# Mixture-of-experts page pipeline: one packed expert code per row, code words loaded per group, a third hidden buffer, and a longer lag before the down product

A Trainium2 kernel in raw Bass, reviewed for correctness before it was run.

## The reference

~~~python
import numpy as np
import jax
import jax.numpy as jnp
def _softmax(x, axis=-1):
    return jax.nn.softmax(x, axis=axis)
def _gelu(x):
    return jax.nn.gelu(x, approximate=True)
def _silu(x):
    return jax.nn.silu(x)
def _sigmoid(x):
    return jax.nn.sigmoid(x)
def _layernorm(x, axis=-1, eps=1e-05):
    m = jnp.mean(x, axis=axis, keepdims=True)
    v = jnp.var(x, axis=axis, keepdims=True)
    return (x - m) / jnp.sqrt(v + eps)
def _scatter_add(tgt, idx, src, axis=0):
    return tgt.at[idx].add(src)
def _segment_sum(src, seg, n):
    return jax.ops.segment_sum(src, seg, n)
kernel_name = 'mk_metaformer_d1_conv_nchw256_r4_e692e5'
def setup_inputs(seed: int=0):
    np.random.seed(seed)
    _w = jnp.asarray
    def _rec_inputs():
        import jax
        import jax.numpy as jnp
        _gk = jax.random.key(seed)
        x = -0.0003929 + 0.9999 * jax.random.normal(jax.random.fold_in(_gk, 1), (16, 64, 32, 32), jnp.float32)
        return x
    x = _rec_inputs()
    def _L0_conv_setup():
        import jax, jax.numpy as jnp
        import numpy as np
        @jax.custom_vjp
        def bsign(x):
            return jnp.sign(x)
        def _bsign_fwd(x):
            return (jnp.sign(x), x)
        def _bsign_bwd(x, g):
            return (g * (jnp.abs(x) <= 1.0).astype(g.dtype),)
        bsign.defvjp(_bsign_fwd, _bsign_bwd)
        def _conv(x, w):
            return jax.lax.conv_general_dilated(x, w, window_strides=(1, 1), padding='VALID', dimension_numbers=('NCHW', 'OIHW', 'NCHW'))
        def _bn(x, gamma, beta, mean, var, eps=1e-05):
            inv = gamma * jax.lax.rsqrt(var + eps)
            return x * inv[None, :, None, None] + (beta - mean * inv)[None, :, None, None]
        def _pad(x):
            return jnp.pad(x, ((0, 0), (0, 0), (0, 1), (1, 1)))
        key = jax.random.key(seed)
        k0, k1, k2 = jax.random.split(key, 3)
        B, C, H, W = (16, 64, 32, 32)
        x = jax.random.normal(k0, (B, C, H, W), jnp.float32)
        w1 = jax.random.normal(k1, (C, C, 2, 3), jnp.float32) * 0.05
        w2 = jax.random.normal(k2, (C, C, 2, 3), jnp.float32) * 0.05
        ones = jnp.ones((C,), jnp.float32)
        zeros = jnp.zeros((C,), jnp.float32)
        return dict(x=x, w1=w1, gamma1=ones, beta1=zeros, mean1=zeros, var1=ones, w2=w2, gamma2=ones, beta2=zeros, mean2=zeros, var2=ones)
    _L0_conv_all = _L0_conv_setup()
    _L0_conv_in = {k: v for k, v in _L0_conv_all.items() if k in ('w1', 'gamma1', 'beta1', 'mean1', 'var1', 'w2', 'gamma2', 'beta2', 'mean2', 'var2')}
    del _L0_conv_all
    def _L0_ffn_setup():
        import jax, jax.numpy as jnp
        import numpy as np
        D_MODEL = 64
        N_EXPERTS = 16
        HIDDEN = 128
        SCALE = 0.02
        key = jax.random.key(seed)
        ks = jax.random.split(key, 5)
        x = jax.random.normal(ks[0], (4, 2048, D_MODEL), dtype=jnp.float32)
        gate_w = jax.random.normal(ks[1], (D_MODEL, N_EXPERTS), dtype=jnp.float32) * SCALE
        gate_b = jnp.zeros((N_EXPERTS,), dtype=jnp.float32)
        w1 = jax.random.normal(ks[2], (N_EXPERTS, D_MODEL, HIDDEN), dtype=jnp.float32) * SCALE
        w2 = jax.random.normal(ks[3], (N_EXPERTS, D_MODEL, HIDDEN), dtype=jnp.float32) * SCALE
        w3 = jax.random.normal(ks[4], (N_EXPERTS, HIDDEN, D_MODEL), dtype=jnp.float32) * SCALE
        return {'x': x, 'gate_w': gate_w, 'gate_b': gate_b, 'w1': w1, 'w2': w2, 'w3': w3}
    _L0_ffn_all = _L0_ffn_setup()
    _L0_ffn_in = {k: v for k, v in _L0_ffn_all.items() if k in ('gate_w', 'gate_b', 'w1', 'w2', 'w3')}
    del _L0_ffn_all
    return {'x': x, 'L0_conv_w1': _L0_conv_in['w1'], 'L0_conv_gamma1': _L0_conv_in['gamma1'], 'L0_conv_beta1': _L0_conv_in['beta1'], 'L0_conv_mean1': _L0_conv_in['mean1'], 'L0_conv_var1': _L0_conv_in['var1'], 'L0_conv_w2': _L0_conv_in['w2'], 'L0_conv_gamma2': _L0_conv_in['gamma2'], 'L0_conv_beta2': _L0_conv_in['beta2'], 'L0_conv_mean2': _L0_conv_in['mean2'], 'L0_conv_var2': _L0_conv_in['var2'], 'L0_ffn_gate_w': _L0_ffn_in['gate_w'], 'L0_ffn_gate_b': _L0_ffn_in['gate_b'], 'L0_ffn_w1': _L0_ffn_in['w1'], 'L0_ffn_w2': _L0_ffn_in['w2'], 'L0_ffn_w3': _L0_ffn_in['w3']}
def reference(x, L0_conv_w1, L0_conv_gamma1, L0_conv_beta1, L0_conv_mean1, L0_conv_var1, L0_conv_w2, L0_conv_gamma2, L0_conv_beta2, L0_conv_mean2, L0_conv_var2, L0_ffn_gate_w, L0_ffn_gate_b, L0_ffn_w1, L0_ffn_w2, L0_ffn_w3):
    import jax
    import jax.numpy as jnp
    def _L0_conv_ref(x, w1, gamma1, beta1, mean1, var1, w2, gamma2, beta2, mean2, var2):
        import jax, jax.numpy as jnp
        import numpy as np
        @jax.custom_vjp
        def bsign(x):
            return jnp.sign(x)
        def _bsign_fwd(x):
            return (jnp.sign(x), x)
        def _bsign_bwd(x, g):
            return (g * (jnp.abs(x) <= 1.0).astype(g.dtype),)
        bsign.defvjp(_bsign_fwd, _bsign_bwd)
        def _conv(x, w):
            return jax.lax.conv_general_dilated(x, w, window_strides=(1, 1), padding='VALID', dimension_numbers=('NCHW', 'OIHW', 'NCHW'))
        def _bn(x, gamma, beta, mean, var, eps=1e-05):
            inv = gamma * jax.lax.rsqrt(var + eps)
            return x * inv[None, :, None, None] + (beta - mean * inv)[None, :, None, None]
        def _pad(x):
            return jnp.pad(x, ((0, 0), (0, 0), (0, 1), (1, 1)))
        out = _pad(x)
        out = _conv(bsign(out), bsign(w1))
        out = jax.nn.relu(_bn(out, gamma1, beta1, mean1, var1))
        out = _pad(out)
        out = _conv(bsign(out), bsign(w2))
        out = _bn(out, gamma2, beta2, mean2, var2) + x
        return jax.nn.relu(out)
    def _L0_ffn_ref(x, gate_w, gate_b, w1, w2, w3):
        import jax, jax.numpy as jnp
        import numpy as np
        D_MODEL = 64
        N_EXPERTS = 16
        HIDDEN = 128
        SCALE = 0.02
        n_experts = w1.shape[0]
        logits = jnp.einsum('bsd,de->bse', x, gate_w) + gate_b
        probs = jax.nn.softmax(logits, axis=-1)
        top_probs, top_idx = jax.lax.top_k(probs, 2)
        top_probs = top_probs / jnp.sum(top_probs, axis=-1, keepdims=True)
        dispatch = jnp.sum(jax.nn.one_hot(top_idx, n_experts, dtype=x.dtype) * top_probs[..., None], axis=-2)
        h1 = jnp.einsum('bsd,edh->bseh', x, w1)
        h2 = jnp.einsum('bsd,edh->bseh', x, w2)
        hidden = jax.nn.silu(h1) * h2
        expert_out = jnp.einsum('bseh,eho->bseo', hidden, w3)
        return jnp.einsum('bseo,bse->bso', expert_out, dispatch)
    def _gn(v, G=32, eps=1e-05):
        B_, C_, H_, W_ = v.shape
        g = v.reshape(B_, G, C_ // G, H_, W_)
        m = jnp.mean(g, axis=(2, 3, 4), keepdims=True)
        s = jnp.var(g, axis=(2, 3, 4), keepdims=True)
        return ((g - m) / jnp.sqrt(s + eps)).reshape(v.shape)
    def _ln_c(v, eps=1e-06):
        m = jnp.mean(v, axis=1, keepdims=True)
        s = jnp.var(v, axis=1, keepdims=True)
        return (v - m) / jnp.sqrt(s + eps)
    def _ln_t(v, eps=1e-05):
        m = jnp.mean(v, axis=-1, keepdims=True)
        s = jnp.var(v, axis=-1, keepdims=True)
        return (v - m) / jnp.sqrt(s + eps)
    def _to_tokens(v):
        B_, C_, H_, W_ = v.shape
        return v.reshape(B_, C_, H_ * W_).transpose(0, 2, 1)
    def _from_tokens(t, like):
        B_, C_, H_, W_ = like.shape
        return t.transpose(0, 2, 1).reshape(B_, C_, H_, W_)
    x = x + _L0_conv_ref(_ln_c(x), L0_conv_w1, L0_conv_gamma1, L0_conv_beta1, L0_conv_mean1, L0_conv_var1, L0_conv_w2, L0_conv_gamma2, L0_conv_beta2, L0_conv_mean2, L0_conv_var2)
    t = _to_tokens(x)
    t = t + _L0_ffn_ref(_ln_t(t), L0_ffn_gate_w, L0_ffn_gate_b, L0_ffn_w1, L0_ffn_w2, L0_ffn_w3)
    x = _from_tokens(t, x)
    return x
_drawn_inputs = setup_inputs
def setup_inputs(seed=0):
    import zlib
    import numpy as np
    out = dict(_drawn_inputs(seed))
    spreads = {'L0_conv_gamma1': (1.0, 0.2),
     'L0_conv_beta1': (0.0, 0.1),
     'L0_conv_mean1': (0.0, 0.1),
     'L0_conv_var1': (1.0, 0.2),
     'L0_conv_gamma2': (1.0, 0.2),
     'L0_conv_beta2': (0.0, 0.8),
     'L0_conv_mean2': (0.0, 0.8),
     'L0_conv_var2': (1.0, 0.2),
     'L0_ffn_gate_b': (0.0, 0.8)}
    factors = {'L0_ffn_gate_w': 8.0, 'L0_ffn_w1': 8.0, 'L0_ffn_w2': 8.0, 'L0_ffn_w3': 8.0}
    for name, (base, spread) in spreads.items():
        noise = np.random.default_rng([zlib.crc32(name.encode()), seed]).standard_normal(out[name].shape)
        drawn = base * np.exp(spread * noise) if base else spread * noise
        out[name] = jnp.asarray(drawn.astype(out[name].dtype))
    for name, factor in factors.items():
        out[name] = (out[name] * factor).astype(out[name].dtype)
    return out
~~~

## The kernel before

This version passed the check below.

Parts that the change does not touch are left out, as marked.

~~~python
from contextlib import ExitStack
import concourse.bass as bass
from concourse import mybir
ALU = mybir.AluOpType
ACT = mybir.ActivationFunctionType
AX = mybir.AxisListType
F32 = mybir.dt.float32
F32R = mybir.dt.float32r
BF16 = mybir.dt.bfloat16
F16 = mybir.dt.float16
U32 = mybir.dt.uint32
I32 = mybir.dt.int32
P = 128
EPS_CONV_LN = 1e-6
EPS_TOKEN_LN = 1e-5
EPS_BN = 1e-5
MASKED = -3.0e38
LEAST_WEIGHT = 2.0 ** -30
EXPONENT_BITS = 0x7F800000
LINES = 20
PER_LINE = 4
def times(a, b):
    if a == 0 or b == 0:
        return 0
    return (0, 1, 2, 3)[1 + (a - 1 + b - 1) % 3]
def expert_on(line, place):
    if line >= 16:
        return 4 * (line - 16) + place
    return 4 * place + (times(line // 4, place) ^ (line % 4))
AT_OFFSET, AT_WEIGHT, AT_TOKEN, ROW = 64, 68, 72, 76
NOWHERE = 1 << 20
def metaformer_kernel(nc, x, w1, gamma1, beta1, mean1, var1, w2, gamma2, beta2, mean2, var2,
                      gate_w, gate_b, ffn_w1, ffn_w2, ffn_w3, out):
    B, C, H, W = x.shape
    E, D, HID = ffn_w1.shape
    _, _, KH, KW = w1.shape
    HW = H * W
    PAIRS = B // 2
    CW = 512
    CH = HW // CW
    ROWS = CW // W
    TPC = CW // P
    TILES = 2 * CH * TPC
    TOKENS = B * HW
    PAGES = TOKENS // P + LINES - 1
    BY = 4
    GROUPS = -(-PAGES // BY)
    STRIDE = 2 * D
    PAYLOADS = 3
    LOADS = 8
    OUTS = 4
    TAPS = [(i, j) for i in range(KH) for j in range(KW)]
    assert C == D == 64 and 2 * C == P and HID == P and CH == 2 and E == 16 and TILES == 16
    x_pairs = x.rearrange("(q two) c h w -> q (two c) (h w)", two=2)
    out_pairs = out.rearrange("(q two) c h w -> q (two c) (h w)", two=2)
    pages = nc.dram_tensor("pages", [GROUPS * BY * P, ROW], F32, kind="Internal").ap()
    results = nc.dram_tensor("results", [TOKENS, D], F32, kind="Internal").ap()
    with ExitStack() as ctx:
        def sb(name, shape, dt):
            return ctx.enter_context(nc.sbuf_tensor(name, shape, dt))
        def bank(name, cols=CW):
            return ctx.enter_context(nc.psum_tensor(name, [P, cols], F32))
        def sem(name):
            return ctx.enter_context(nc.semaphore(name))
# ... lines 65 to 83 left out
        first_rank = sb("first_rank", [P, E], F32)
        rank_int = sb("rank_int", [P, E], I32)
        place_int = sb("place_int", [P, 1], I32)
        place_bits = sb("place_bits", [P, 8], I32)
        place = sb("place", [P, 8], F32)
        counted = sb("counted", [P, 8], I32)
        counted_f = sb("counted_f", [P, 8], F32)
        on_line = sb("on_line", [P, LINES], F32)
        on_tile = sb("on_tile", [P, 8], F32)
        incident = sb("incident", [P, 8, LINES], BF16)
        codes = sb("codes", [P, LINES], F32)
        token_int = sb("token_int", [P, TILES], I32)
        both_eps = sb("both_eps", [P, 2], F32)
        up_raw = sb("up_raw", [P, 2, E, HID], F32)
        up_w = sb("up_w", [P, E, 2, 2, HID], F32R)
        down_raw = sb("down_raw", [P, E, D], F32)
        down_w = sb("down_w", [P, E, STRIDE], F16)
        blank = up_w[:, :, :, :, :].rearrange("p e a m h -> p (e a m h)").bitcast(F32)[:, 0:37 * ROW]
        blank = blank.rearrange("p (r w) -> p r w", w=ROW)
        largest = sb("largest", [P, 3], F32)
        largest_all = sb("largest_all", [P, 3], F32)
# ... lines 105 to 108 left out
        xc = sb("xc", [P, HW], F32)
        sq = sb("sq", [P, HW], F32)
        sq2 = sb("sq2", [P, HW], F32)
        var_eps = sb("var_eps", [P, 2, TILES], F32)
# ... lines 113 to 125 left out
        pick2 = sb("pick2", [P, TILES, E], F32)
        best = sb("best", [P, 4, TILES], F32)
        gap = sb("gap", [P, TILES], F32)
        gap_tanh = sb("gap_tanh", [P, TILES], F32)
        share = sb("share", [P, 2, TILES], F32)
        chosen = sb("chosen", [P, TILES, E], BF16)
        chosen_t = sb("chosen_t", [P, 2, P], BF16)
        by_y = sb("by_y", [P, TILES, PER_LINE], F32)
        line_hot = sb("line_hot", [P, TILES + 1, LINES], BF16)
        upright = sb("upright", [P, TILES], F32)
        coded = sb("coded", [P, TILES, LINES], F32)
        code = sb("code", [P, TILES], F32)
        code_int = sb("code_int", [P, TILES], I32)
        rank_old = sb("rank_old", [P, TILES, LINES], F32)
        slot = sb("slot", [P, TILES], F32)
        slot_int = [sb(f"slot_int{i}", [P, TILES], U32) for i in range(PAYLOADS)]
        payload = [sb(f"payload{i}", [P, TILES, ROW], F32) for i in range(PAYLOADS)]
        filled_int = sb("filled_int", [P, LINES], I32)
        left_int = sb("left_int", [P, LINES], I32)
        left_b = sb("left_b", [P, LINES], BF16)
        full = sb("full", [P, LINES], F32)
        begun = [sb(f"begun{i}", [P, LINES], F32) for i in range(2)]
        added = sb("added", [P, LINES], F32)
        summed = [sb(f"summed{i}", [P, 17 + LINES], F32) for i in range(2)]
        offset = sb("offset", [P, LINES], F32)
        base = sb("base", [P, LINES], F32)
        back = sb("back", [P, LINES], F32)
        base_old = sb("base_old", [P, LINES], F32)
        page_in = [sb(f"page_in{i}", [P, BY, ROW], F32) for i in range(LOADS)]
        xs = [sb(f"xs{i}", [P, CW], F32R) for i in range(2)]
        act_s = [sb(f"act_s{i}", [P, CW], F32) for i in range(2)]
        scaled = sb("scaled", [P, CW], F32)
        hidden = [sb(f"hidden{i}", [P, CW], F32) for i in range(2)]
        hidden_hi = [sb(f"hidden_hi{i}", [P, CW], F16) for i in range(2)]
        hidden_lo = [sb(f"hidden_lo{i}", [P, CW], F16) for i in range(2)]
        low_sum = [sb(f"low_sum{i}", [P, BY, D], F32) for i in range(2)]
        result = [sb(f"result{i}", [P, BY, D], F32) for i in range(LOADS)]
        result_in = [up_w[:, 2 * q:2 * q + 2, :, :, :].rearrange("p e a m h -> p (e a m h)").bitcast(F32)
                     .rearrange("p (t d) -> p t d", d=D) for q in range(PAIRS)]
        out_sb = [up_raw[:, i // 2, 8 * (i % 2):8 * (i % 2) + 8, :].rearrange("p e h -> p (e h)") for i in range(OUTS)]
        up = [bank(f"up{i}", 2 * CW) for i in range(2)]
        turn = [bank(f"turn{i}") for i in range(2)]
        small = bank("small")
        lines = bank("lines")
        cen = [up[0][:, c * CW:(c + 1) * CW] for c in range(CH)]
        cv = [up[1][:, c * CW:(c + 1) * CW] for c in range(CH)]
        var_ps = [small[:, n * TILES:(n + 1) * TILES] for n in range(2)]
        gate_ps = small[:, 32:32 + TILES * E]
# ... lines 174 to 196 left out
        scattered = [sem(f"scattered{i}") for i in range(PAYLOADS)]
        page_loaded = [sem(f"page_loaded{i}") for i in range(LOADS)]
        rows_turned, xs_hi_ready, xs_ready = sem("rows_turned"), sem("xs_hi_ready"), sem("xs_ready")
        up_ready, silu_done, hidden_done = sem("up_ready"), sem("silu_done"), sem("hidden_done")
        hidden_turned, hi_done, lo_done = sem("hidden_turned"), sem("hi_done"), sem("lo_done")
        down_done, low_read, result_ready = sem("down_done"), sem("low_read"), sem("result_ready")
        returned = [sem(f"returned{i}") for i in range(LOADS)]
        result_loaded = [sem(f"result_loaded{q}") for q in range(PAIRS)]
        back_ready, back_read = sem("back_ready"), sem("back_read")
        stored = [sem(f"stored{i}") for i in range(OUTS)]
        PM_IDENT, PM_MEAN, PM_GATE, PM_TABLES, PM_BN = 3, 8, 11, 36, 37
        DM_CENTER, DM_ZEROS, DM_TWICE, DM_EPS, DM_ALL = 5, 8, 10, 12, 15
        WM_LARGEST, WM_SCALED, WM_ALL = 4, 13, 14
        block = ctx.enter_context(nc.Block())
        def cols(c):
            return slice(c * CW, (c + 1) * CW)
        def pages_of(g):
            return min(BY, PAGES - BY * g)
        last_down = {BY * g + pages_of(g) + 3: g for g in range(GROUPS)}
        @block.sync
        def _(sp):
            def load(q):
                if q >= 2:
                    sp.wait_ge(x2_ready, CH * (q - 1))
                sp.dma_start(x_in[q % 2][:, :], x_pairs[q]).then_inc(x_loaded[q % 2], 16)
            load(0)
            sp.dma_start(conv_raw[0:C, :], w1.rearrange("o c i j -> o (c i j)")).then_inc(conv_in, 16)
            sp.dma_start(conv_raw[C:P, :], w2.rearrange("o c i j -> o (c i j)")).then_inc(conv_in, 16)
            for i, v in enumerate((gamma1, beta1, mean1, var1, gamma2, beta2, mean2, var2)):
                sp.dma_start(bn_rows[i:i + 1, :], v.rearrange("(one c) -> one c", one=1)).then_inc(bn_in, 16)
            sp.wait_ge(pool_made, PM_GATE)
# ... lines 228 to 234 left out
            load(1)
            for m, w in enumerate((ffn_w1, ffn_w2)):
                for half in range(2):
                    sp.dma_start(up_raw[half * D:(half + 1) * D, m, :, :],
# ... lines 239 to 242 left out
            for i in range(PAYLOADS):
                sp.wait_ge(scattered[i], 16 * TILES * len(range(i, PAIRS, PAYLOADS)))
            for g in range(GROUPS):
                n = pages_of(g)
                if g >= LOADS:
                    sp.wait_ge(returned[g % LOADS], 16 * BY * (g // LOADS))
                sp.dma_start(page_in[g % LOADS][:, 0:n, :],
                             pages[g * BY * P:(g * BY + n) * P, :].rearrange("(n p) w -> p n w", p=P))\
                    .then_inc(page_loaded[g % LOADS], 16)
            for i in range(LOADS):
                sp.wait_ge(returned[i], 16 * sum(pages_of(g) for g in range(i, GROUPS, LOADS)))
            for q in range(PAIRS):
                sp.dma_start(result_in[q],
# ... lines 256 to 260 left out
        def _(pool):
# ... lines 262 to 288 left out
            for l in range(LINES):
                number = sum(expert_on(l, j) << (4 * j) for j in range(PER_LINE))
                pool.memset(codes[:, l:l + 1], float(number)).then_inc(pool_made, 1)
            pool.wait_ge(dve_made, DM_EPS)
            pool.tensor_tensor(bn_tmp[:, :, 0:1], bn_tmp[:, :, 0:1],
                               minus_half[:, 0:2].unsqueeze(2), ALU.pow).then_inc(pool_made, 1)
            pool.wait_ge(blanked, 64)
            def scatter(q, part):
# ... lines 297 to 333 left out
            for n in range(PAGES):
# ... lines 335 to 337 left out
                pool.indirect_dma_start(
                    out=results, out_offset=bass.IndirectOffsetOnAxis(
                        ap=page_in[g % LOADS][:, k, AT_TOKEN:AT_TOKEN + 1].bitcast(U32), axis=0),
                    in_=result[g % LOADS][:, k, :], in_offset=None,
                    bounds_check=TOKENS - 1, oob_is_err=False).then_inc(returned[g % LOADS], 16)
        @block.scalar
        def _(act):
# ... lines 345 to 357 left out
            def square(c, q):
                if q and c == 0:
                    act.wait_ge(var_ready, q)
                act.activation(sq[:, cols(c)], cen[c], ACT.Square).then_inc(squared, 1)
            def copy(c, q):
                if q and c == 0:
# ... lines 364 to 451 left out
            def rows_high(g):
                act.wait_ge(rows_turned, g + 1)
                if g >= 2:
                    act.wait_ge(up_ready, BY * (g - 1))
                width = pages_of(g) * P
                act.activation(xs[g % 2][0:D, 0:width], small[0:D, 0:width], ACT.Copy).then_inc(xs_hi_ready, 1)
            def silu(n):
                act.wait_ge(up_ready, n + 1)
                if n >= 2:
                    act.wait_ge(hidden_done, n - 1)
                gates = up[n % 2][:, :].rearrange("p (j m h) -> p j m h", j=PER_LINE, m=2)[:, :, 0, :]
                last = act.activation(act_s[n % 2][:, :].rearrange("p (j h) -> p j h", j=PER_LINE), gates, ACT.Silu)
                if n % 2 == 1:
                    g, k = n // BY, n % BY
                    if n >= 3:
                        act.wait_ge(hidden_done, n - 1)
                    for j in range(PER_LINE):
                        last = act.activation(scaled[:, j * HID:(j + 1) * HID],
                                              up[1][:, (2 * j + 1) * HID:(2 * j + 2) * HID], ACT.Copy,
                                              scale=page_in[g % LOADS][:, k, AT_WEIGHT + j:AT_WEIGHT + j + 1])
                last.then_inc(silu_done, 1)
            def hidden_high(n):
                act.wait_ge(hidden_turned, n + 1)
                if n >= 2:
                    act.wait_ge(down_done, n - 1)
                act.activation(hidden_hi[n % 2][:, :], turn[n % 2][:, :], ACT.Copy).then_inc(hi_done, 1)
            def low_copy(g):
                n = pages_of(g)
                act.wait_ge(down_done, BY * g + n)
                if g >= 2:
                    act.wait_ge(result_ready, g - 1)
                both = lines[:, :].rearrange("p (n a d) -> p n a d", n=BY, a=2)
                act.activation(low_sum[g % 2][:, 0:n, :], both[:, 0:n, 1, :], ACT.Copy).then_inc(low_read, 1)
            rows_high(0)
            for n in range(PAGES + 4):
                if n in last_down:
                    low_copy(last_down[n])
                if n < PAGES:
                    silu(n)
                if 0 <= n - 2 < PAGES:
                    hidden_high(n - 2)
                if n % BY == 2 and n // BY + 1 < GROUPS:
                    rows_high(n // BY + 1)
            for q in range(PAIRS):
                act.wait_ge(back_read, CH * (q + 1))
                act.dma_start(out_pairs[q], out_sb[q % OUTS]).then_inc(stored[q % OUTS], 16)
        @block.tensor
        def _(pe):
            def transpose_taps():
                pe.wait_ge(taps_signed, 2)
                turned_taps = turn[0][:, :].bitcast(BF16)
                for t in range(len(TAPS)):
                    last = pe.transpose(turned_taps[:, t * P:(t + 1) * P],
                                        conv_sign[:, t, :, :].rearrange("p a c -> p (a c)"), ident_b[:, :])
                last.then_inc(taps_turned, 1)
            def transpose_batch_norms():
                pe.wait_ge(dve_made, DM_TWICE)
                pe.transpose(turn[1][:, 0:8], bn_twice[:, :, :].rearrange("v a c -> v (a c)"), ident[0:8, 0:8])\
                    .then_inc(bn_turned, 1)
            def center(c, q):
# ... lines 512 to 515 left out
                for half in range(2):
                    at = slice(c * CW + half * CW // 2, c * CW + (half + 1) * CW // 2)
                    last = pe.matmul(cen[c][:, half * CW // 2:(half + 1) * CW // 2], center_mat[:, :],
                                     x_in[q % 2][:, at], start=True, stop=True)
                last.then_inc(centered, 1)
            def center2(c, q):
                pe.wait_ge(copied, CH * q + c + 1)
                pe.wait_ge(x2_ready, CH * q + c + 1)
                for half in range(2):
                    at = slice(c * CW + half * CW // 2, c * CW + (half + 1) * CW // 2)
                    last = pe.matmul(cen[c][:, half * CW // 2:(half + 1) * CW // 2], center_mat[:, :],
                                     x2[:, q, at], start=True, stop=True)
                last.then_inc(centered2, 1)
            def conv(which, c, q):
                if which == 0:
                    if c == 0:
                        pe.wait_ge(signed, CH * (q + 1) + 1)
                    if q:
                        pe.wait_ge(conv2_read, CH * (q - 1) + c + 1)
                else:
                    pe.wait_ge(conv1_read, CH * (q + 1))
                image = (sign1, sign2)[which]
                for t, (i, j) in enumerate(TAPS):
                    last = pe.matmul(cv[c], conv_w[:, which, t, :],
                                     image[:, c * ROWS + i:(c + 1) * ROWS + i, j:j + W],
                                     start=(t == 0), stop=(t == len(TAPS) - 1))
                last.then_inc((conv1_ready, conv2_ready)[which], 1)
            def variance(n, q):
                pe.wait_ge((squared, squared2)[n], CH * (q + 1))
                if n == 0 and q:
                    pe.wait_ge(gate_read, q)
                if n == 1:
# ... lines 548 to 592 left out
            def rank(q):
                pe.wait_ge(hot_ready, q + 1)
                pe.matmul(rank_ps, upper_b[:, :], line_hot[:, :, :], start=True, stop=False, skip_group_check=True)
                pe.matmul(rank_ps, ident_b[:, :], left_b[:, :].unsqueeze(1).to_broadcast([P, TILES + 1, LINES]),
                          start=False, stop=False, skip_group_check=True)
                for s in range(1, TILES + 1):
# ... lines 599 to 602 left out
            for t in range(PAIRS + 1):
# ... lines 604 to 631 left out
                if front:
# ... lines 633 to 635 left out
                    for c in range(CH):
                        turn_channels(c, q)
                    if q == 0:
                        pe.wait_ge(gate_in, 48)
                    gate(q)
            def turn_rows(g):
                pe.wait_ge(page_loaded[g % LOADS], 16 * (g // LOADS + 1))
                if g:
                    pe.wait_ge(xs_ready, g)
                for k in range(pages_of(g)):
                    last = pe.transpose(small[0:D, k * P:(k + 1) * P], page_in[g % LOADS][:, k, 0:D], ident[:, :])
                last.then_inc(rows_turned, 1)
            def experts_of(n):
                g, k = n // BY, n % BY
                _, values = nc.values_load_multi_w_load_instructions(
                    page_in[g % LOADS][0:1, k, AT_OFFSET:AT_OFFSET + PER_LINE].bitcast(I32),
                    engines=[mybir.EngineType.PE], min_val=0, max_val=(E - 1) * STRIDE,
                    skip_runtime_bounds_check_because="every row's offsets are masked to an expert's number when made")
                return values
            def up_product(n, experts):
                g, k = n // BY, n % BY
                pe.wait_ge(xs_ready, g + 1)
                if n >= 2:
                    pe.wait_ge(hidden_done, n - 1)
                weights = up_w[:, :, :, :, :].rearrange("p e a m h -> p (e a m h)")
                for j, e in enumerate(experts):
                    target = up[n % 2][:, 2 * j * HID:2 * (j + 1) * HID]
                    pe.matmul(target, xs[g % 2][:, k * P:(k + 1) * P], weights[:, bass.ds(e * 4, 2 * HID)],
                              start=True, stop=False)
                    last = pe.matmul(target, xs[g % 2][:, k * P:(k + 1) * P], weights[:, bass.ds(e * 4 + 2 * HID, 2 * HID)],
                                     start=False, stop=True)
                last.then_inc(up_ready, 1)
            def turn_hidden(n):
                pe.wait_ge(hidden_done, n + 1)
                if n >= 2:
                    pe.wait_ge(lo_done, n - 1)
                for j in range(PER_LINE):
                    last = pe.transpose(turn[n % 2][:, j * P:(j + 1) * P], hidden[n % 2][:, j * P:(j + 1) * P],
                                        ident[:, :])
                last.then_inc(hidden_turned, 1)
            def down_product(n, experts):
                pe.wait_ge(lo_done, n + 1)
                g, k = n // BY, n % BY
                if k == 0 and g:
                    pe.wait_ge(result_ready, g)
                weights = down_w[:, :, :].rearrange("p e w -> p (e w)")
                at = k * 2 * D
                for j, e in enumerate(experts):
                    pe.matmul(lines[:, at:at + 2 * D], hidden_hi[n % 2][:, j * P:(j + 1) * P],
                              weights[:, bass.ds(e, 2 * D)], start=(j == 0), stop=False, skip_group_check=True)
                    last = pe.matmul(lines[:, at:at + D], hidden_lo[n % 2][:, j * P:(j + 1) * P],
                                     weights[:, bass.ds(e, D)], start=False, stop=(j == PER_LINE - 1),
                                     skip_group_check=True)
                last.then_inc(down_done, 1)
            pe.wait_ge(lo_made, 3)
            turn_rows(0)
            experts = {}
            for n in range(PAGES + 3):
                if n < PAGES:
                    experts[n] = experts_of(n)
                    up_product(n, experts[n])
                if 0 <= n - 2 < PAGES:
                    turn_hidden(n - 2)
                if n % BY == 1 and n // BY + 1 < GROUPS:
                    turn_rows(n // BY + 1)
                if 0 <= n - 3 < PAGES:
                    down_product(n - 3, experts.pop(n - 3))
            for q in range(PAIRS):
                pe.wait_ge(result_loaded[q], 16)
                for c in range(CH):
                    if q >= 2:
                        pe.wait_ge(back_read, CH * (q - 2) + c + 1)
                    for t in range(TPC):
                        j = c * TPC + t
                        last = pe.transpose(up[q % 2][:, c * CW + t * P:c * CW + (t + 1) * P],
                                            result_in[q][:, 2 * j:2 * j + 2, :].rearrange("p a d -> p (a d)"),
                                            ident[:, :])
                    last.then_inc(back_ready, 1)
        @block.vector
        def _(dve):
            dve.memset(warm[:, :], 0.0).then_inc(dve_made, 1)
            dve.memset(blank, 0.0).then_inc(tables_made, 1)
            dve.wait_ge(tables_made, 1)
            dve.memset(blank[:, :, AT_TOKEN:AT_TOKEN + 1].bitcast(I32), NOWHERE).then_inc(tables_made, 1)
            dve.wait_ge(pool_made, PM_MEAN - 1)
            dve.tensor_copy(ident_b[:, :], ident[:, :]).then_inc(dve_made, 1)
            dve.tensor_tensor(center_mat[:, :], ident[:, :], mean_mat[:, :], ALU.subtract).then_inc(dve_made, 1)
            for n, eps in enumerate((EPS_CONV_LN, EPS_TOKEN_LN)):
                dve.memset(both_eps[:, n:n + 1], eps).then_inc(dve_made, 1)
            for zeroed in (sign1[:, :, :], sign2[:, :, :], conv_w[:, :, :, :]):
# ... lines 726 to 729 left out
            def batch_norms(part):
                if part == 0:
                    dve.wait_ge(bn_in, 16 * 8)
                    dve.tensor_copy(bn_twice[:, :, :], bn_rows[:, :].unsqueeze(1).to_broadcast([8, 2, C]))\
                        .then_inc(dve_made, 1)
                    return
                if part == 1:
                    dve.wait_ge(bn_turned, 1)
                    dve.tensor_copy(bn_raw[:, :], turn[1][:, 0:8]).then_inc(dve_made, 1)
                    dve.wait_ge(dve_made, DM_TWICE + 1)
                    dve.tensor_scalar(bn_tmp[:, :, 0:1], raw[:, :, 3:4], EPS_BN, None, ALU.add).then_inc(dve_made, 1)
                    return
                dve.wait_ge(pool_made, PM_BN)
                dve.tensor_tensor(bn[:, :, 0:1], bn_tmp[:, :, 0:1], raw[:, :, 0:1], ALU.mult).then_inc(dve_made, 1)
# ... lines 744 to 748 left out
            def place_taps():
                dve.wait_ge(taps_turned, 1)
                dve.wait_ge(dve_made, DM_ZEROS)
                turned_taps = turn[0][:, :].bitcast(BF16)[:, 0:len(TAPS) * P]
                turned_taps = turned_taps.rearrange("p (t k o) -> p t k o", t=len(TAPS), k=2)
                for half in range(2):
# ... lines 755 to 758 left out
            def make_tables():
# ... lines 760 to 770 left out
                dve.tensor_copy(counted_f[:, :], counted[:, :]).then_inc(tables_made, 1)
                dve.tensor_scalar(place_bits[:, 0:1], place_int[:, :], 3, None, ALU.bitwise_and).then_inc(tables_made, 1)
                dve.tensor_scalar(place_bits[:, 4:5], place_int[:, :], 2, 3, ALU.logical_shift_right, ALU.bitwise_and)\
                    .then_inc(tables_made, 1)
# ... lines 775 to 844 left out
            def x_norm(c, q):
                dve.wait_ge(norm_ready, CH * q + c + 1)
                dve.wait_ge(copied, CH * q + c + 1)
                dve.tensor_tensor(x_ln[:, cols(c)], turn[c][:, :], xc[:, cols(c)], ALU.mult).then_inc(x_ln_ready, 1)
            def conv2(c, q):
                dve.wait_ge(conv2_ready, CH * q + c + 1)
# ... lines 851 to 883 left out
            def first_choice(q):
# ... lines 885 to 888 left out
                then(dve.tensor_tensor(logits[:, :, :], logits[:, :, :],
                                       gate_bias[:, :].unsqueeze(1).to_broadcast([P, TILES, E]), ALU.add))
                settled()
                top_one(0, pick1)
# ... lines 893 to 898 left out
            def shares(q):
# ... lines 900 to 909 left out
                points = pick1[:, :, :].rearrange("p t (x y) -> p t x y", y=4)
                then(dve.tensor_reduce(payload[q % PAYLOADS][:, :, AT_WEIGHT:AT_WEIGHT + PER_LINE], points, AX.X,
                                       ALU.add))
                then(dve.tensor_reduce(by_y[:, :, :], points.rearrange("p t x y -> p t y x"), AX.X, ALU.add))
# ... lines 914 to 918 left out
            def line_parts(q):
                rows = payload[q % PAYLOADS]
                dve.wait_ge(hot_ready, q + 1)
                then(dve.tensor_reduce(upright[:, :], line_hot[:, 0:TILES, 16:LINES], AX.X, ALU.max))
                then(dve.tensor_tensor(coded[:, :, :], line_hot[:, 0:TILES, :],
                                       codes[:, :].unsqueeze(1).to_broadcast([P, TILES, LINES]), ALU.mult))
                settled(1)
                then(dve.copy_predicated(rows[:, :, AT_WEIGHT:AT_WEIGHT + PER_LINE],
                                         spread(upright[:, :].bitcast(U32), PER_LINE), by_y[:, :, :]))
                settled(1)
                then(dve.tensor_reduce(code[:, :], coded[:, :, :], AX.X, ALU.add))
                settled()
                then(dve.tensor_copy(code_int[:, :], code[:, :]))
                settled()
                at = rows[:, :, AT_OFFSET:AT_OFFSET + PER_LINE].bitcast(I32)
                for j in range(PER_LINE):
                    shift = 7 - 4 * j
                    then(dve.tensor_scalar(at[:, :, j], code_int[:, :], abs(shift), 15 * STRIDE,
                                           ALU.logical_shift_left if shift > 0 else ALU.logical_shift_right,
                                           ALU.bitwise_and))
                then(dve.tensor_scalar(rows[:, :, AT_TOKEN:AT_TOKEN + 1].bitcast(I32), token_int[:, :].unsqueeze(2),
                                       q * TILES * P, None, ALU.add))
            def paging(q):
                total = rank_ps[:, TILES, :]
                was, now = begun[q % 2], begun[(q + 1) % 2]
                dve.wait_ge(ranks_ready, q + 1)
                then(dve.tensor_copy(filled_int[:, :], total))
                settled()
                then(dve.tensor_scalar(left_int[:, :], filled_int[:, :], P - 1, None, ALU.bitwise_and))
                settled()
                then(dve.tensor_tensor(full[:, :], filled_int[:, :], left_int[:, :], ALU.subtract))
                then(dve.tensor_scalar(now[:, :], left_int[:, :], 0.0, None, ALU.is_gt))
# ... lines 951 to 955 left out
                settled()
                for k, shift in enumerate((1, 2, 4, 8, 16)):
                    then(dve.tensor_tensor(summed[(k + 1) % 2][:, 16:], summed[k % 2][:, 16:],
                                           summed[k % 2][:, 16 - shift:17 + LINES - shift], ALU.add))
                    settled()
                then(dve.scalar_tensor_tensor(out=offset[:, :], in0=was[:, :], scalar=-float(P),
# ... lines 962 to 974 left out
            def slots(q):
                def each(a):
                    return a[:, :].unsqueeze(1).to_broadcast([P, TILES, LINES])
                rank = rank_ps[:, 0:TILES, :]
                then(dve.scalar_tensor_tensor(out=rank_old[:, :, :], in0=rank, scalar=float(P), in1=each(back),
                                              op0=ALU.is_lt, op1=ALU.mult))
                settled()
                then(dve.tensor_tensor(rank_old[:, :, :], rank_old[:, :, :], rank, ALU.add))
                settled()
                then(dve.tensor_tensor(rank_old[:, :, :], rank_old[:, :, :], each(offset), ALU.add))
                settled()
                then(dve.tensor_tensor(rank_old[:, :, :], rank_old[:, :, :], line_hot[:, 0:TILES, :], ALU.mult))
# ... lines 987 to 1028 left out
                    for m in range(3):
                        find_largest(m)
                if q == 4:
                    scale_weights()
            def rows_low(g):
                width = pages_of(g) * P
                dve.wait_ge(xs_hi_ready, g + 1)
                dve.tensor_tensor(xs[g % 2][D:P, 0:width], small[0:D, 0:width], xs[g % 2][0:D, 0:width].bitcast(F32),
                                  ALU.subtract).then_inc(xs_ready, 1)
            def hide(n):
                g, k = n // BY, n % BY
                dve.wait_ge(silu_done, n + 1)
                if n >= 2:
                    dve.wait_ge(hidden_turned, n - 1)
                if n % 2 == 1:
                    dve.tensor_tensor(hidden[n % 2][:, :], scaled[:, :], act_s[n % 2][:, :], ALU.mult)\
                        .then_inc(hidden_done, 1)
                    return
                values = up[n % 2][:, :].rearrange("p (j m h) -> p j m h", j=PER_LINE, m=2)[:, :, 1, :]
                for j in range(PER_LINE):
                    at = slice(j * HID, (j + 1) * HID)
                    last = dve.scalar_tensor_tensor(
                        out=hidden[n % 2][:, at], in0=values[:, j, :],
                        scalar=page_in[g % LOADS][:, k, AT_WEIGHT + j:AT_WEIGHT + j + 1],
                        in1=act_s[n % 2][:, at], op0=ALU.mult, op1=ALU.mult)
                last.then_inc(hidden_done, 1)
            def hidden_low(n):
                dve.wait_ge(hi_done, n + 1)
                dve.tensor_tensor(hidden_lo[n % 2][:, :], turn[n % 2][:, :], hidden_hi[n % 2][:, :], ALU.subtract)\
                    .then_inc(lo_done, 1)
            def add_halves(g):
                n = pages_of(g)
                dve.wait_ge(low_read, g + 1)
                if g >= LOADS:
                    dve.wait_ge(returned[g % LOADS], 16 * BY * (g // LOADS))
                both = lines[:, :].rearrange("p (n a d) -> p n a d", n=BY, a=2)
                dve.tensor_tensor(result[g % LOADS][:, 0:n, :], both[:, 0:n, 0, :], low_sum[g % 2][:, 0:n, :],
                                  ALU.add).then_inc(result_ready, 1)
            rows_low(0)
            for n in range(PAGES + 4):
                if n in last_down:
                    add_halves(last_down[n])
                if n < PAGES:
                    hide(n)
                if 0 <= n - 2 < PAGES:
                    hidden_low(n - 2)
                if n % BY == 2 and n // BY + 1 < GROUPS:
                    rows_low(n // BY + 1)
            for q in range(PAIRS):
                for c in range(CH):
                    dve.wait_ge(back_ready, CH * q + c + 1)
                    if c == 0 and q >= OUTS:
                        dve.wait_ge(stored[q % OUTS], 16 * (q // OUTS))
                    dve.scalar_tensor_tensor(out=out_sb[q % OUTS][:, cols(c)], in0=up[q % 2][:, cols(c)],
                                             scalar=unscale[:, 1:2], in1=x2[:, q, cols(c)],
                                             op0=ALU.mult, op1=ALU.add).then_inc(back_read, 1)
_INS = ["x", "L0_conv_w1", "L0_conv_gamma1", "L0_conv_beta1", "L0_conv_mean1", "L0_conv_var1",
        "L0_conv_w2", "L0_conv_gamma2", "L0_conv_beta2", "L0_conv_mean2", "L0_conv_var2",
        "L0_ffn_gate_w", "L0_ffn_gate_b", "L0_ffn_w1", "L0_ffn_w2", "L0_ffn_w3"]
def kernel(**inputs):
    import numpy as _np
    import concourse.bacc as _bacc
    from concourse import mybir as _mybir
    from concourse.bass_utils import run_bass_kernel_spmd as _run
    nc = _bacc.Bacc("TRN2", target_bir_lowering=False, num_devices=1)
    arrays, args = {}, []
    for name in _INS:
        a = _np.ascontiguousarray(inputs[name])
        arrays[f"in_{name}"] = a
        args.append(nc.dram_tensor(f"in_{name}", a.shape, _mybir.dt.from_np(a.dtype), kind="ExternalInput").ap())
    shape = arrays["in_x"].shape
    args.append(nc.dram_tensor("out_0", shape, _mybir.dt.float32, kind="ExternalOutput").ap())
    metaformer_kernel(nc, *args)
    r = _run(nc, [arrays], core_ids=[0])
    return r.results[0]["out_0"]
~~~

## The change

Each row now carries one 16-bit word holding its four expert numbers instead of four ready-made offsets. The tensor engine loads one group's words at a time and derives both weight offsets by shift and mask, so there are fewer register loads and fewer vector instructions per tile. A third `hidden` buffer, taken from the idle `sq`, and a `LAG` of 4 between up and down products let ScalarE and VectorE finish the previous page's split without stalling the tensor engine.

~~~diff
--- before.py
+++ after.py
@@ -26,9 +26,9 @@
 def expert_on(line, place):
     if line >= 16:
         return 4 * (line - 16) + place
     return 4 * place + (times(line // 4, place) ^ (line % 4))
-AT_OFFSET, AT_WEIGHT, AT_TOKEN, ROW = 64, 68, 72, 76
+AT_CODE, AT_WEIGHT, AT_TOKEN, ROW = 64, 68, 72, 76
 NOWHERE = 1 << 20
 def metaformer_kernel(nc, x, w1, gamma1, beta1, mean1, var1, w2, gamma2, beta2, mean2, var2,
                       gate_w, gate_b, ffn_w1, ffn_w2, ffn_w3, out):
     B, C, H, W = x.shape
@@ -48,8 +48,9 @@
     STRIDE = 2 * D
     PAYLOADS = 3
     LOADS = 8
     OUTS = 4
+    LAG = 4
     TAPS = [(i, j) for i in range(KH) for j in range(KW)]
     assert C == D == 64 and 2 * C == P and HID == P and CH == 2 and E == 16 and TILES == 16
     x_pairs = x.rearrange("(q two) c h w -> q (two c) (h w)", two=2)
     out_pairs = out.rearrange("(q two) c h w -> q (two c) (h w)", two=2)
@@ -134,9 +135,8 @@
         line_hot = sb("line_hot", [P, TILES + 1, LINES], BF16)
         upright = sb("upright", [P, TILES], F32)
         coded = sb("coded", [P, TILES, LINES], F32)
         code = sb("code", [P, TILES], F32)
-        code_int = sb("code_int", [P, TILES], I32)
         rank_old = sb("rank_old", [P, TILES, LINES], F32)
         slot = sb("slot", [P, TILES], F32)
         slot_int = [sb(f"slot_int{i}", [P, TILES], U32) for i in range(PAYLOADS)]
         payload = [sb(f"payload{i}", [P, TILES, ROW], F32) for i in range(PAYLOADS)]
@@ -154,9 +154,9 @@
         page_in = [sb(f"page_in{i}", [P, BY, ROW], F32) for i in range(LOADS)]
         xs = [sb(f"xs{i}", [P, CW], F32R) for i in range(2)]
         act_s = [sb(f"act_s{i}", [P, CW], F32) for i in range(2)]
         scaled = sb("scaled", [P, CW], F32)
-        hidden = [sb(f"hidden{i}", [P, CW], F32) for i in range(2)]
+        hidden = [sb(f"hidden{i}", [P, CW], F32) for i in range(2)] + [sq[:, 0:CW]]
         hidden_hi = [sb(f"hidden_hi{i}", [P, CW], F16) for i in range(2)]
         hidden_lo = [sb(f"hidden_lo{i}", [P, CW], F16) for i in range(2)]
         low_sum = [sb(f"low_sum{i}", [P, BY, D], F32) for i in range(2)]
         result = [sb(f"result{i}", [P, BY, D], F32) for i in range(LOADS)]
@@ -211,9 +211,9 @@
         def cols(c):
             return slice(c * CW, (c + 1) * CW)
         def pages_of(g):
             return min(BY, PAGES - BY * g)
-        last_down = {BY * g + pages_of(g) + 3: g for g in range(GROUPS)}
+        last_down = {BY * g + pages_of(g) + LAG: g for g in range(GROUPS)}
         @block.sync
         def _(sp):
             def load(q):
                 if q >= 2:
@@ -482,15 +482,15 @@
                     act.wait_ge(result_ready, g - 1)
                 both = lines[:, :].rearrange("p (n a d) -> p n a d", n=BY, a=2)
                 act.activation(low_sum[g % 2][:, 0:n, :], both[:, 0:n, 1, :], ACT.Copy).then_inc(low_read, 1)
             rows_high(0)
-            for n in range(PAGES + 4):
+            for n in range(PAGES + LAG + 1):
                 if n in last_down:
                     low_copy(last_down[n])
+                if 0 <= n - 3 < PAGES:
+                    hidden_high(n - 3)
                 if n < PAGES:
                     silu(n)
-                if 0 <= n - 2 < PAGES:
-                    hidden_high(n - 2)
                 if n % BY == 2 and n // BY + 1 < GROUPS:
                     rows_high(n // BY + 1)
             for q in range(PAIRS):
                 act.wait_ge(back_read, CH * (q + 1))
@@ -644,63 +644,67 @@
                     pe.wait_ge(xs_ready, g)
                 for k in range(pages_of(g)):
                     last = pe.transpose(small[0:D, k * P:(k + 1) * P], page_in[g % LOADS][:, k, 0:D], ident[:, :])
                 last.then_inc(rows_turned, 1)
-            def experts_of(n):
-                g, k = n // BY, n % BY
+            def codes_of(g):
                 _, values = nc.values_load_multi_w_load_instructions(
-                    page_in[g % LOADS][0:1, k, AT_OFFSET:AT_OFFSET + PER_LINE].bitcast(I32),
-                    engines=[mybir.EngineType.PE], min_val=0, max_val=(E - 1) * STRIDE,
-                    skip_runtime_bounds_check_because="every row's offsets are masked to an expert's number when made")
+                    page_in[g % LOADS][0:1, 0:pages_of(g), AT_CODE:AT_CODE + 1].bitcast(I32),
+                    engines=[mybir.EngineType.PE], min_val=0, max_val=2 ** 16 - 1,
+                    skip_runtime_bounds_check_because="a code is four expert numbers of four bits each")
                 return values
-            def up_product(n, experts):
+            def offset_of(word, j, stride):
+                up = stride.bit_length() - 1 - 4 * j
+                return ((word << up) if up > 0 else (word >> -up)) & (15 * stride)
+            def up_product(n):
                 g, k = n // BY, n % BY
                 pe.wait_ge(xs_ready, g + 1)
                 if n >= 2:
                     pe.wait_ge(hidden_done, n - 1)
                 weights = up_w[:, :, :, :, :].rearrange("p e a m h -> p (e a m h)")
-                for j, e in enumerate(experts):
+                for j in range(PER_LINE):
+                    e = offset_of(words[n], j, 4 * HID)
                     target = up[n % 2][:, 2 * j * HID:2 * (j + 1) * HID]
-                    pe.matmul(target, xs[g % 2][:, k * P:(k + 1) * P], weights[:, bass.ds(e * 4, 2 * HID)],
+                    pe.matmul(target, xs[g % 2][:, k * P:(k + 1) * P], weights[:, bass.ds(e, 2 * HID)],
                               start=True, stop=False)
-                    last = pe.matmul(target, xs[g % 2][:, k * P:(k + 1) * P], weights[:, bass.ds(e * 4 + 2 * HID, 2 * HID)],
+                    last = pe.matmul(target, xs[g % 2][:, k * P:(k + 1) * P], weights[:, bass.ds(e + 2 * HID, 2 * HID)],
                                      start=False, stop=True)
                 last.then_inc(up_ready, 1)
             def turn_hidden(n):
                 pe.wait_ge(hidden_done, n + 1)
                 if n >= 2:
                     pe.wait_ge(lo_done, n - 1)
                 for j in range(PER_LINE):
-                    last = pe.transpose(turn[n % 2][:, j * P:(j + 1) * P], hidden[n % 2][:, j * P:(j + 1) * P],
+                    last = pe.transpose(turn[n % 2][:, j * P:(j + 1) * P], hidden[n % 3][:, j * P:(j + 1) * P],
                                         ident[:, :])
                 last.then_inc(hidden_turned, 1)
-            def down_product(n, experts):
+            def down_product(n):
                 pe.wait_ge(lo_done, n + 1)
                 g, k = n // BY, n % BY
                 if k == 0 and g:
                     pe.wait_ge(result_ready, g)
                 weights = down_w[:, :, :].rearrange("p e w -> p (e w)")
                 at = k * 2 * D
-                for j, e in enumerate(experts):
+                for j in range(PER_LINE):
+                    e = offset_of(words[n], j, STRIDE)
                     pe.matmul(lines[:, at:at + 2 * D], hidden_hi[n % 2][:, j * P:(j + 1) * P],
                               weights[:, bass.ds(e, 2 * D)], start=(j == 0), stop=False, skip_group_check=True)
                     last = pe.matmul(lines[:, at:at + D], hidden_lo[n % 2][:, j * P:(j + 1) * P],
                                      weights[:, bass.ds(e, D)], start=False, stop=(j == PER_LINE - 1),
                                      skip_group_check=True)
                 last.then_inc(down_done, 1)
             pe.wait_ge(lo_made, 3)
             turn_rows(0)
-            experts = {}
-            for n in range(PAGES + 3):
+            words = list(codes_of(0))
+            for n in range(PAGES + LAG):
                 if n < PAGES:
-                    experts[n] = experts_of(n)
-                    up_product(n, experts[n])
+                    up_product(n)
+                if n % BY == 1 and n // BY + 1 < GROUPS:
+                    turn_rows(n // BY + 1)
+                    words.extend(codes_of(n // BY + 1))
                 if 0 <= n - 2 < PAGES:
                     turn_hidden(n - 2)
-                if n % BY == 1 and n // BY + 1 < GROUPS:
-                    turn_rows(n // BY + 1)
-                if 0 <= n - 3 < PAGES:
-                    down_product(n - 3, experts.pop(n - 3))
+                if 0 <= n - LAG < PAGES:
+                    down_product(n - LAG)
             for q in range(PAIRS):
                 pe.wait_ge(result_loaded[q], 16)
                 for c in range(CH):
                     if q >= 2:
@@ -927,16 +931,9 @@
                                          spread(upright[:, :].bitcast(U32), PER_LINE), by_y[:, :, :]))
                 settled(1)
                 then(dve.tensor_reduce(code[:, :], coded[:, :, :], AX.X, ALU.add))
                 settled()
-                then(dve.tensor_copy(code_int[:, :], code[:, :]))
-                settled()
-                at = rows[:, :, AT_OFFSET:AT_OFFSET + PER_LINE].bitcast(I32)
-                for j in range(PER_LINE):
-                    shift = 7 - 4 * j
-                    then(dve.tensor_scalar(at[:, :, j], code_int[:, :], abs(shift), 15 * STRIDE,
-                                           ALU.logical_shift_left if shift > 0 else ALU.logical_shift_right,
-                                           ALU.bitwise_and))
+                then(dve.tensor_copy(rows[:, :, AT_CODE:AT_CODE + 1].bitcast(I32), code[:, :].unsqueeze(2)))
                 then(dve.tensor_scalar(rows[:, :, AT_TOKEN:AT_TOKEN + 1].bitcast(I32), token_int[:, :].unsqueeze(2),
                                        q * TILES * P, None, ALU.add))
             def paging(q):
                 total = rank_ps[:, TILES, :]
@@ -1037,19 +1034,19 @@
                                   ALU.subtract).then_inc(xs_ready, 1)
             def hide(n):
                 g, k = n // BY, n % BY
                 dve.wait_ge(silu_done, n + 1)
-                if n >= 2:
-                    dve.wait_ge(hidden_turned, n - 1)
+                if n >= 3:
+                    dve.wait_ge(hidden_turned, n - 2)
                 if n % 2 == 1:
-                    dve.tensor_tensor(hidden[n % 2][:, :], scaled[:, :], act_s[n % 2][:, :], ALU.mult)\
+                    dve.tensor_tensor(hidden[n % 3][:, :], scaled[:, :], act_s[n % 2][:, :], ALU.mult)\
                         .then_inc(hidden_done, 1)
                     return
                 values = up[n % 2][:, :].rearrange("p (j m h) -> p j m h", j=PER_LINE, m=2)[:, :, 1, :]
                 for j in range(PER_LINE):
                     at = slice(j * HID, (j + 1) * HID)
                     last = dve.scalar_tensor_tensor(
-                        out=hidden[n % 2][:, at], in0=values[:, j, :],
+                        out=hidden[n % 3][:, at], in0=values[:, j, :],
                         scalar=page_in[g % LOADS][:, k, AT_WEIGHT + j:AT_WEIGHT + j + 1],
                         in1=act_s[n % 2][:, at], op0=ALU.mult, op1=ALU.mult)
                 last.then_inc(hidden_done, 1)
             def hidden_low(n):
@@ -1064,15 +1061,15 @@
                 both = lines[:, :].rearrange("p (n a d) -> p n a d", n=BY, a=2)
                 dve.tensor_tensor(result[g % LOADS][:, 0:n, :], both[:, 0:n, 0, :], low_sum[g % 2][:, 0:n, :],
                                   ALU.add).then_inc(result_ready, 1)
             rows_low(0)
-            for n in range(PAGES + 4):
+            for n in range(PAGES + LAG + 1):
                 if n in last_down:
                     add_halves(last_down[n])
+                if 0 <= n - 3 < PAGES:
+                    hidden_low(n - 3)
                 if n < PAGES:
                     hide(n)
-                if 0 <= n - 2 < PAGES:
-                    hidden_low(n - 2)
                 if n % BY == 2 and n // BY + 1 < GROUPS:
                     rows_low(n // BY + 1)
             for q in range(PAIRS):
                 for c in range(CH):
~~~

## The check

The check is the build for the chip, then a run in the instruction-level simulator with its race detector on. The run must end, and the outputs must be finite and agree with the reference within bounds. The ways it can end:

A. it passes
B. a data race: two accesses to the same memory (SBUF, PSUM or DRAM) that nothing orders, a PSUM bank conflict among them
C. a semaphore race: a wait that different increments can meet, or an increment or clear that is not ordered with a wait and can change what the wait sees
D. deadlock or hang: instructions wait on each other for ever, whether the build finds the cycle, the simulator stops, or the run times out
E. NaN or inf turns up in an output or on the way
F. wrong values: finite, but they differ from the reference by more than the check allows
G. a read of memory that was never written or still holds another tile's data, or an access out of bounds
H. the build refuses the kernel: no space, an operand or instruction that the hardware rules do not allow, or a check of the builder such as low-precision accumulation
I. the chip stops the program with an error

## The review, before the run

Sizes: PAGES = 128 + 19 = 147 and GROUPS = 37, with 3 pages in the last group.

**Deadlock, trip by trip.**
- PE trip n runs up(n), turn_hidden(n-2) and down(n-4).
- up(n) needs `hidden_done` n-1, which is hide(n-2), DVE trip n-2.
- turn_hidden(n-2) needs hide(n-2) and hidden_low(n-4), the latter in DVE trip n-1.
- down(n-4) needs hidden_low(n-4), also trip n-1.
- With n-4 = 4g, down also needs `result_ready` g. That is add_halves(g-1), first in DVE trip 4g+4 = n. It needs low_copy(g-1), first in ACT trip n, which needs down(4g-1) from PE trip n-1.
- ACT trip n runs hidden_high(n-3), which needs turn_hidden(n-3) and down(n-5), both PE trip n-1. Its silu(n) needs only up(n), the first work of PE trip n, and older hides.
- DVE trip n needs ACT trip n and turn_hidden(n-3).

No cycle appears.

**Tail.** `last_down` has keys 8, 12, …, 148, 151, and ACT and DVE run n = 0..151. PE runs to 150, so down(146) is issued. The final low_copy waits for `down_done` 147, which is reached.

**Buffers.**
- `hidden[n % 3]`: hide(n) waits `hidden_turned, n - 2`, so turn_hidden(n-3), the last reader, is done. Both hide branches and the transpose use `% 3`.
- `sq[:, 0:CW]` as the third buffer: its last visible reader is the variance matmul, earlier in PE order than up(2). hide(2) waits `silu_done` 3, which follows `up_ready` 3.
- `turn[n % 2]`: PE waits `lo_done, n - 1`, so both readers of page n-2 are finished.
- `hidden_hi` and `hidden_lo`: ACT waits `down_done, n - 1`. DVE follows through `hi_done`.
- `act_s`, `scaled` and `up`: their `hidden_done, n - 1` waits are unchanged and still cover page n-2.
- `lines` is one PSUM bank. PE holds at k == 0 for `result_ready`, and DVE reads after `low_read`, so no two engines meet in it. The Trainium skill (PSUM — Partial Sum Buffer) requires that separation per bank and quadrant.
- `xs` and `small`: their waits are untouched.

**Codes.**
- `codes` holds up to 65535, exact in fp32. The one-hot multiply, sum and conversion to I32 stay exact. `settled()` stands before the copy into `AT_CODE`.
- For stride 512 the shifts are 9, 5, 1, -3 with mask 7680. For stride 128 they are 7, 3, -1, -5 with mask 1920. Each puts the right nibble at the right offset, and no shift is 0.
- The largest up slice ends at 7680 + 256 + 256 = 8192, and the down slice at 1920 + 128 = 2048. Both fit exactly.
- Empty pages carry code 0 from `blank`, so they select expert 0.
- `codes_of(g)` follows the `page_loaded` wait in `turn_rows(g)`. Words for group g+1 are appended at trip 4g+1 and first used at 4g+4. The total is 147 words.
- Words whose use is still ahead number about 12, against 16 offsets before. The Python list keeps older ones, which matters only if registers are freed by reference.

**Uninitialised bytes.** Columns 65..67 of `payload` are no longer written by the visible code, yet the scatter presumably still moves the whole 76-column row. Every visible reader of `page_in` takes columns 0..63, 64, 68..71 or 72, so these values reach no arithmetic. Columns 73..75 already had no visible writer in the passing version, so carrying unused columns may be tolerated. If hidden code cleared only 73..75, this becomes an exposure.

**Build.** The register load now takes a `[1, 4, 1]` operand with a 76-element step, and `[1, 3, 1]` for the last group, instead of `[1, 4]` contiguous. The offsets rely on `<<`, `>>` and `&` being accepted in register expressions, and on the mask bounding the slice. Nothing visible proves these, but nothing contradicts them. `hidden[2]` is a slice rather than a tensor; `cen[c]` is already indexed that way.

The least trusted place is `codes_of` with `offset_of`, followed by the unwritten payload columns.

Chances: A 0.65, B 0.05, C 0.02, D 0.05, E 0.05, F 0.04, G 0.04, H 0.09, I 0.01.

Forecast: A.

## The result

The version read memory that it had not written, or went out of bounds.

~~~text
RuntimeError: Attempt to read data for sbuf tensor payload0 (id: 83) accessed memory that's partially uninitialized
~~~

## The repair

A later version passed the same check. Against the failing version:

~~~diff
--- before.py
+++ after.py
@@ -21,19 +21,19 @@
 PER_LINE = 4
 def times(a, b):
     if a == 0 or b == 0:
         return 0
     return (0, 1, 2, 3)[1 + (a - 1 + b - 1) % 3]
 def expert_on(line, place):
     if line >= 16:
         return 4 * (line - 16) + place
     return 4 * place + (times(line // 4, place) ^ (line % 4))
-AT_CODE, AT_WEIGHT, AT_TOKEN, ROW = 64, 68, 72, 76
+AT_CODE, AT_WEIGHT, AT_TOKEN, ROW = 64, 65, 69, 72
 NOWHERE = 1 << 20
 def metaformer_kernel(nc, x, w1, gamma1, beta1, mean1, var1, w2, gamma2, beta2, mean2, var2,
                       gate_w, gate_b, ffn_w1, ffn_w2, ffn_w3, out):
     B, C, H, W = x.shape
     E, D, HID = ffn_w1.shape
     _, _, KH, KW = w1.shape
     HW = H * W
     PAIRS = B // 2
     CW = 512
~~~

## Why

**The fault.** The change narrows one field of the payload row and leaves the other fields where they were. Before, `AT_OFFSET` was 64 and `line_parts` filled four columns:

`for j in range(PER_LINE):` … `then(dve.tensor_scalar(at[:, :, j], code_int[:, :], abs(shift), 15 * STRIDE,`

With `PER_LINE = 4`, that wrote columns 64, 65, 66 and 67. The change replaces the loop by one copy:

`then(dve.tensor_copy(rows[:, :, AT_CODE:AT_CODE + 1].bitcast(I32), code[:, :].unsqueeze(2)))`

This writes column 64 alone. The layout line becomes `AT_CODE, AT_WEIGHT, AT_TOKEN, ROW = 64, 68, 72, 76`, so the weights still fill 68 to 71 and the token still sits at 72. Columns 65, 66 and 67 lie inside the row and have lost the only writer shown.

**The message.** The tool names `payload0` and says "partially uninitialized". Buffer 0 is `payload[q % PAYLOADS]` for q = 0, its first use. For each of the 16 tiles its columns 64, 68 to 71 and 72 are filled, and 65 to 67 never were. The instruction that reads a whole payload row is most likely the scatter from `payload` to `pages`. Its body is in lines left out, and the message names no instruction, so this part is inference. No use of the values is needed: moving the bytes out of SBUF is already a read.

**The repair.** The only line changed is the layout:

`AT_CODE, AT_WEIGHT, AT_TOKEN, ROW = 64, 65, 69, 72`

The code is at 64, the weights at 65 to 68 and the token at 69. `AT_WEIGHT` now equals `AT_CODE + 1`, and `AT_TOKEN` equals `AT_WEIGHT + PER_LINE`. No column between the code and the token is without a writer. The visible readers and writers use the names, so they move together; `blank`, `pages`, `payload` and `page_in` take their width from `ROW`. This is a cure, because the gap of unwritten columns between the code and the weights no longer exists. It also shortens each row from 304 to 288 bytes.

**What has nothing to do with it.** The repaired version passed with everything else in the change unaltered: `LAG = 4`, the third `hidden` buffer in `sq[:, 0:CW]`, the `% 3` indices and their waits, the reordered trips on ScalarE and VectorE, `codes_of` and `offset_of`. None of them causes this message or another failure of the check.

**What stays open.** Columns 73 to 75 had no writer in the shown lines of the first version, and 70 and 71 have none in the repaired one, yet both passed. Either a left-out line fills the row from `AT_TOKEN + 1` to `ROW`, or the scatter stops after the token. The evidence does not say which. Both agree with the fault, since 65 to 67 lie before the token either way. Another change, clearing columns 65 to 67 of each payload once, with the clear ordered before the first scatter, should also satisfy the checker; not run.

## On a chip

By the code shown, probably only the checker objects: the stale words in columns 65 to 67 would travel with the row, but the visible consumers of `page_in` take columns 0 to 63, 64, 68 to 71 and 72. This rests on the code alone; no chip run is shown, and some lines are left out.

## The review in hindsight

The review found the right columns and listed them second among its doubts, but then discounted them. It wrote that 65 to 67 "are no longer written by the visible code" and that the scatter "presumably still moves the whole 76-column row". The step that went wrong is "Columns 73..75 already had no visible writer in the passing version, so carrying unused columns may be tolerated."

That took a missing visible writer as evidence of tolerance. A pass under a checker that tracks unwritten memory points rather to a writer, or a shorter transfer, in the lines left out. The review named a hidden writer of 73..75 in its next sentence but gave G only 0.04.

It also leaned on "these values reach no arithmetic". That asks whether a value matters, whereas the check asks whether the bytes are read. A DMA that moves them is such a read.

The diff was enough to rank this first: the removed loop wrote four columns, its replacement writes one, and `AT_WEIGHT` stayed at 68. The review named `codes_of` with `offset_of` as the place of least trust; that code passed unchanged in the repaired version. Its findings on the lag, the third buffer and the offset arithmetic agree with that pass.

## What to carry to other kernels

When a change narrows a field in a packed row, write down every column from the first field to the row's width and name its writer, then compare that with the span that a copy or DMA moves. A column that no computation uses is still read when the row is moved, and the simulator refuses it if it was never written. Moving the later fields up to close the gap removed the fault here with one line of constants.
